# A change to a kernel

A Trainium2 kernel in raw Bass. Each change is traced through the code before it is run; then its result is given, and at the end why.

## The inputs

From the reference program:

~~~python
kernel_name = 'mk_pixart_resid_d4_seqx_r8_13fe7b'
~~~

The reference program's inputs, by name, type and shape:

~~~text
x: float32 [2, 512, 128]
ctx_1024: float32 [2, 77, 128]
condB_tau: float32 [2]
fside_BxS2_0: float32 [2, 77]
condB_pt: float32 [2]
_lenS2: int32 [2]
L0_xcond_Wq: float32 [128, 128]
L0_xcond_bq: float32 [128]
L0_xcond_Wk: float32 [128, 128]
L0_xcond_bk: float32 [128]
L0_xcond_Wv: float32 [128, 128]
L0_xcond_bv: float32 [128]
L0_xcond_Wo: float32 [128, 128]
L0_xcond_bo: float32 [128]
L0_ffn_Wr: float32 [128, 8]
L0_ffn_W1: float32 [8, 128, 512]
L0_ffn_b1: float32 [8, 512]
L0_ffn_W2: float32 [8, 512, 128]
L0_ffn_b2: float32 [8, 128]
L1_xcond_Wq: float32 [128, 128]
L1_xcond_bq: float32 [128]
L1_xcond_Wk: float32 [128, 128]
L1_xcond_bk: float32 [128]
L1_xcond_Wv: float32 [128, 128]
L1_xcond_bv: float32 [128]
L1_xcond_Wo: float32 [128, 128]
L1_xcond_bo: float32 [128]
L1_ffn_router_w: float32 [16, 128]
L1_ffn_gate_up_proj: float32 [16, 128, 256]
L1_ffn_down_proj: float32 [16, 128, 128]
L1_ffn_shared_gate_w: float32 [512, 128]
L1_ffn_shared_up_w: float32 [512, 128]
L1_ffn_shared_down_w: float32 [128, 512]
L2_xcond_W_a: float32 [128, 128]
L2_xcond_W_c: float32 [128, 256]
L2_ffn_sg: float32 [352, 128]
L2_ffn_su: float32 [352, 128]
L2_ffn_sd: float32 [128, 352]
L2_ffn_rg: float32 [7, 352, 128]
L2_ffn_ru: float32 [7, 352, 128]
L2_ffn_rd: float32 [7, 128, 352]
L2_ffn_wr: float32 [7, 128]
L2_ffn_rb: float32 [7]
L3_xcond_Wq: float32 [128, 128]
L3_xcond_bq: float32 [128]
L3_xcond_Wk: float32 [128, 128]
L3_xcond_bk: float32 [128]
L3_xcond_Wv: float32 [128, 128]
L3_xcond_bv: float32 [128]
L3_xcond_Wo: float32 [128, 128]
L3_xcond_bo: float32 [128]
L3_ffn_wqkv: float32 [2, 128, 1536]
L3_ffn_q_scale: float32 [2, 64]
L3_ffn_k_scale: float32 [2, 64]
L3_ffn_wo: float32 [2, 512, 128]
L3_ffn_ln_g: float32 [2, 128]
L3_ffn_ln_b: float32 [2, 128]
L3_ffn_w1: float32 [2, 128, 682]
L3_ffn_b1: float32 [2, 682]
L3_ffn_w2: float32 [2, 341, 128]
L3_ffn_b2: float32 [2, 128]
~~~

## The kernel

This version passes the check below. Parts that the changes do not touch are left out, as marked.

~~~python
from contextlib import ExitStack
import numpy as np
import concourse.bass as bass
from concourse import mybir
F32 = mybir.dt.float32
F32R = mybir.dt.float32r
BF16 = mybir.dt.bfloat16
U32 = mybir.dt.uint32
I32 = mybir.dt.int32
ACT = mybir.ActivationFunctionType
ALU = mybir.AluOpType
AX = mybir.AxisListType
P = 128
B = 2
S = 512
T = B * S
NT = T // P
HT = NT // B
L = 77
EPS = 1e-5
H = 16
DK = P // H
G = 4
HG = H // G
GW = HG * L
NC = -(-H * L // P)
VW = H * (DK + 1)
VG = B * NC // 4
# ... lines 29 to 31 left out
LH = 8
# ... lines 33 to 39 left out
C_ID = 0
C_KM = C_ID + P
C_DM = C_KM + HG
C_VM = C_DM + 2
# ... lines 44 to 47 left out
NCONST = C_MS + P + WIN
V_BQ = 0
V_BK = V_BQ + 3 * G
V_BV = V_BK + 3 * G
# ... lines 52 to 63 left out
NVEC = V_QS + DEPTH * 4 * LD
NROW = 3 * P
# ... lines 66 to 76 left out
        self.engine, self.semaphore, self.value = engine, semaphore, 0
# ... lines 78 to 82 left out
def build(nc, d, out, stages):
    plans, n_ring = moe_plan()
    ctx = ExitStack()
    with ctx:
# ... lines 87 to 90 left out
        ps = ctx.enter_context(nc.psum_tensor("ps", [P, 8, S], F32))
        bank = [ps[:, i, :] for i in range(8)]
        x = sb("x", [P, NT, P])
        xn = sb("xn", [P, NT, P])
        x_hi = sb("x_hi", [P, T], F32R)
        x_lo = sb("x_lo", [P, T], F32R)
        cst = sb("cst", [P, NCONST])
        vec = sb("vec", [P, NVEC])
        ident = cst[:, C_ID:C_ID + P]
        stats = sb("stats", [P, NT, 12])
        mv = sb("mv", [P, NT, 2])
        ve = sb("ve", [P, NT])
        rstd = sb("rstd", [P, NT])
        mhalf = sb("mhalf", [P, 16])
        gate = sb("gate", [P, 3, S])
# ... lines 106 to 109 left out
        ytmp = sb("ytmp", [P, 2, S])
# ... lines 111 to 114 left out
        rows = sb("rows", [1, NROW], F32, early)
        ones = sb("ones", [1, P], F32, early)
        aw = sb("aw", [P, 3, 1024], F32, early)
        ctxT = sb("ctxT", [P, B * L], F32, early)
        ctx_rep = sb("ctx_rep", [P, B, NC * P], F32, early)
        wq_hi = sb("wq_hi", [P, G * 96], F32R, early)
        wq_lo = sb("wq_lo", [P, G * 96], F32R, early)
        wo_hi = sb("wo_hi", [P, P], F32R, early)
        wo_lo = sb("wo_lo", [P, P], F32R, early)
        tau_s = sb("tau_s", [P, B * L], F32, early)
# ... lines 125 to 128 left out
        k_f = sb("k_f", [96, G, B * L], F32, early)
        k_x = sb("k_x", [96, G, B * L], F32R, early)
        k_st = sb("k_st", [P, B, G, GW], F32R, early)
        v_bd = sb("v_bd", [P, B * NC, H, DK + 1], F32, early)
        brow = sb("brow", [1, P], F32, early)
# ... lines 134 to 144 left out
        qs = sb("qs", [P, G, T], F32R, att)
        e_sb = sb("e_sb", [P, 2, NC * P], F32, att)
        pT = sb("pT", [P, 2, NC * P], F32, att)
        mx = sb("mx", [P, 2, H], F32, att)
        rsum = sb("rsum", [P, 2, H], F32, att)
# ... lines 150 to 208 left out
        o_hi = sb("o_hi", [P, 2, INNER], F32R, late)
        o_lo = sb("o_lo", [P, 2, INNER], F32R, late)
        late.close()
        s = {n: sem(n) for n in (
            "ld_cst", "ld_x", "ld_ctx", "ld_aw", "ld_aw_more", "ld_rw", "ld_l2", "ld_w0", "ld_w1", "ld_w2", "ld_row", "ld_w3", "ld_rope",
            "stored",
# ... lines 215 to 221 stand in the diff
            "clo_ready", "t_ps", "tanh_ready",
            "lg_ps", "rt_sub", "rt_exp", "cw_ready", "cT_ps", "cT_ready", "cb_ready",
            "whi_ready", "wlo_ready", "hid_ps", "scaled", "gate_ready", "prod_ready", "ahi_ready", "alo_ready",
            "out_ps", "y_taken", "acc_added", "yT_ps",
            "w3hi_ready", "w3lo_ready", "rope_ready", "q3_ps", "k3_ps", "v3_ps", "sq_ready", "v3_ready", "rot_ready", "kr_ready",
            "ssq_ready", "qk_ready", "qkT_ps", "qkT_ready", "sim_ps", "nb_ready", "p3_ready",
# ... lines 228 to 231 left out
        ATT_HEAD = (0, 2, 6)
        MOE_HEAD = (1, 3, 5)
# ... lines 234 to 236 left out
        n_ring = sum(p["experts"] for m, p in enumerate(plans) if ("moe", m) in order)
        WIDTH = (1024, 384, 1088)
        before = {st: 2 * n for n, st in enumerate(order)}
        n_units = [len(p["units"]) for p in plans]
        unit_base = [sum(n_units[:m]) for m in range(3)] + [sum(n_units), sum(n_units) + B * CH3]
        prod_base = [0, 0, n_units[1], n_units[1] + n_units[2], n_units[1] + n_units[2] + B * CH3]
        group_base = [0, 16, 20, 36, 38]
        cb_base = [0, 8, 24]
        units_through = {}
# ... lines 246 to 251 stand in the diff
        def tiles(b):
            return range(HT * b, HT * (b + 1))
        def first_of_group(kind, e, c):
            return c == 0 and (kind != "top1" or e in (0, 4))
        def last_of_group(kind, chunks, e, c):
            return c == chunks - 1 and (kind != "top1" or e in (3, 19))
# ... lines 258 to 278 left out
        def _(sp):
            sp.dma_start(cst[:, :], d["consts"]).then_inc(s["ld_cst"], 16)
            sp.dma_start(x[:, :, :], d["x"]).then_inc(s["ld_x"], 16)
            sp.dma_start(vec[:, :], d["vec"]).then_inc(s["ld_cst"], 16)
            sp.dma_start(ctxT[:, :], d["ctxT"]).then_inc(s["ld_ctx"], 16)
            sp.dma_start(aw[:, 0, :], d["aw"][:, 0, :]).then_inc(s["ld_aw"], 16)
            sp.dma_start(ctx_rep[:, :, :], d["ctx_rep"]).then_inc(s["ld_ctx"], 16)
            sp.dma_start(rows[:, :], d["rows"]).then_inc(s["ld_ctx"], 16)
            sp.dma_start(rw[:, :], d["rw"]).then_inc(s["ld_rw"], 16)
            sp.dma_start(aw[:, 1:3, :], d["aw"][:, 1:3, :]).then_inc(s["ld_aw_more"], 16)
# ... lines 289 to 291 left out
            for n in range(n_ring):
# ... lines 293 to 296 left out
                src = d["w" + str(m)][n - plans[m]["first"]]
                sp.dma_start(w_raw[:, n % RING, 0:width], src).then_inc(s_w[n % RING], 16)
# ... lines 299 to 316 left out
        def _(pe):
# ... lines 318 to 321 left out
            def turn_x(ln, jx, b):
                pe.wait_ge(s["xn_ready"], 2 * ln + b + 1)
                for k, t in enumerate(tiles(b)):
                    last = pe.transpose(bank[6 + b][:, k * P:(k + 1) * P], xn[:, t, :], ident)
                last.then_inc(s["xT_ps"], 1)
            def head(ln, jx):
                for b in range(B):
                    turn_x(ln, jx, b)
            def attention(i):
                j = ATT_HEAD[i]
                if i == 0:
                    pe.wait_ge(s["ld_cst"], 32)
                    pe.wait_ge(s["ld_ctx"], 48)
                    pe.wait_ge(s["pool_set"], 2)
                else:
                    pe.wait_ge(s["x_added"], before[("att", i)])
                pe.wait_ge(s["ld_aw" if i == 0 else "ld_aw_more"], 16)
                for g in range(G):
# ... lines 340 to 360 stand in the diff
                    pe.wait_ge(s["xlo_ready"], 2 * j + b + 1)
                    for g in range(G):
                        if b == 1:
                            pe.wait_ge(s["q_lo"], 8 * i + g + 1)
                        w = slice(96 * g, 96 * g + 96)
                        three(bank[g][0:96, :], wq_hi[:, w], wq_lo[:, w], half(x_hi, b), half(x_lo, b))\
                            .then_inc(s["q_ps"], 1)
                def scores(t):
                    pe.wait_ge(s["q_lo"], 8 * i + (8 if t >= HT or t == 0 else 4))
                    if t == 0:
                        pe.wait_ge(s["k_ready"], i + 1)
# ... lines 372 to 374 left out
                    for g in range(G):
                        last = pe.matmul(bank[g][:, 0:GW], qs[:, g, t * P:(t + 1) * P], k_st[:, t // HT, g, :],
# ... lines 377 to 388 left out
                def values(t):
                    pe.wait_ge(s["pt_ready"], 3 * (NT * i + t) + 3)
                    if t == 0:
                        pe.wait_ge(s["v_ready"], VG * (i + 1))
                    if t > 0:
                        pe.wait_ge(s["on_ready"], NT * i + t)
                    for c in range(NC):
                        last = pe.matmul(bank[7][:, 0:VW], pT[:, t % 2, c * P:(c + 1) * P],
                                         v_bd[:, (t // HT) * NC + c, :, :].rearrange("p h d -> p (h d)"),
                                         start=(c == 0), stop=(c == NC - 1))
                    last.then_inc(s["pv_ps"], 1)
                def turn_out(b):
# ... lines 401 to 403 left out
                    for k, t in enumerate(tiles(b)):
                        last = pe.transpose(bank[6][:, k * P:(k + 1) * P], on[:, t, :], ident)
                    last.then_inc(s["oT_ps"], 1)
                def project(b):
                    pe.wait_ge(s["oT_lo_ready"], 2 * i + b + 1)
                    pe.wait_ge(s["brow_ready"], i + 1)
                    for k in range(HT):
                        c = slice(k * P, (k + 1) * P)
                        pe.matmul(bank[6][:, c], ones[:, :], brow[:, :], start=True, stop=False)
                        last = three(bank[6][:, c], oT_hi[:, c], oT_lo[:, c], wo_hi[:, :], wo_lo[:, :], start=False)
# ... lines 414 to 426 left out
            def feed_forward(kind, m, jx, units, chunks, hid_w, out_w):
                lag, ub, gb = LAG[kind], unit_base[m], group_base[m]
                for n in range(len(units) + lag):
                    if n < len(units):
                        e, b, c = units[n]
                        r = rows_of(kind, c)
                        if kind == "geglu":
                            pe.wait_ge(s["xlo_ready"], 2 * jx + b + 1)
                            if n == 2:
                                turn_x(m + 5, jx, 1)
# ... lines 437 to 443 left out
                        for up in range(1 if kind == "gelu" else 2):
                            h, lo = hid_w(e, c, up)
                            last = three(bank[2 + 2 * (n % 3) + up][0:r, :], h, lo, half(x_hi, b), half(x_lo, b))
                        last.then_inc(s["hid_ps"], 1)
                    if n == 2 and kind != "geglu":
                        pe.wait_ge(s["cw_ready"], m + 1)
                        ne = 16 if kind == "top1" else 8
                        for hb in range(B):
                            for k, t in enumerate(tiles(hb)):
# ... lines 453 to 470 left out
            def routed(m):
                p = plans[m]
                kind, jx = p["kind"], MOE_HEAD[m]
                head(jx, jx)
                ne, r0 = ((8, 0), (16, 8), (8, 24))[m]
                pe.wait_ge(s["xlo_ready"], 2 * jx + 2)
                pe.wait_ge(s["rw_ready"], 1)
                for t in range(NT):
                    c = slice(t * P, (t + 1) * P)
                    last = three(bank[0][:, t * ne:(t + 1) * ne], x_hi[:, c], x_lo[:, c],
# ... lines 481 to 489 left out
                feed_forward(kind, m, jx, p["units"], p["chunks"], hid_w, out_w)
                for b in range(B):
# ... lines 492 to 498 left out
                    if kind == "top1":
                        for k in range(HT):
                            last = pe.transpose(bank[4 + b][:, k * P:(k + 1) * P], ytmp[:, b, k * P:(k + 1) * P], ident)
                    last.then_inc(s["yT_ps"], 1)
            def l2_attention():
# ... lines 504 to 506 left out
                pe.matmul(bank[4][:, 0:B * L], l2w[:, 0:P], ctxT[:, :], start=True, stop=True).then_inc(s["m_ps"], 1)
                head(j, j)
                pe.wait_ge(s["m_ready"], 1)
                for b in range(B):
                    pe.wait_ge(s["xlo_ready"], 2 * j + b + 1)
# ... lines 512 to 530 left out
            def local(layer):
                m = 3 + layer
                ja, jf = 7 + 2 * layer, 8 + 2 * layer
                for b in range(B):
                    pe.wait_ge(s["x_added"], before[("loc", layer)] - (B - 1 - b if layer else 0))
                    if layer == 0:
                        pe.wait_ge(s["xn_ready"], 2 * 7 + b + 1)
# ... lines 538 to 541 left out
                def proj(t, what):
                    c = slice(t * P, (t + 1) * P)
                    if what == 0:
                        pe.wait_ge(s["xlo_ready"], 2 * ja + (2 if t >= HT or t == 0 else 1))
# ... lines 546 to 627 left out
                def shift(b):
# ... lines 629 to 631 left out
                    pe.matmul(bank[6 + b][:, 0:HT * 64], cst[:, C_SH:C_SH + P], x[:, HT * b:HT * b + HT, 64:P],
                              start=True, stop=False)
                    pe.matmul(bank[6 + b][:, 64:HT * 64], cst[:, C_SE:C_SE + P], x[:, HT * b:HT * b + HT - 1, 64:P],
# ... lines 635 to 686 left out
        def _(act):
            step = Count(act, s["act_step"])
            def split_w(n):
# ... lines 690 to 693 left out
                act.activation(w_hi[:, n % RING, 0:WIDTH[m]], w_raw[:, n % RING, 0:WIDTH[m]], ACT.Copy)\
                    .then_inc(s["whi_ready"], 1)
            def head(jx):
                for b in range(B):
                    act.wait_ge(s["xT_ps"], 2 * jx + b + 1)
                    act.activation(half(x_hi, b), bank[6 + b], ACT.Copy).then_inc(s["xhi_ready"], 1)
            def split_w3(layer, part):
                w = (slice(0, 3 * INNER), slice(3 * INNER, L3W))[part]
                act.wait_ge(s["ld_w3"], 32 * (layer + 1))
# ... lines 703 to 708 stand in the diff
                    act.wait_ge(s["q_ps"], 8 * i + n + 1)
                    if n == 0:
                        act.wait_ge(s["pool_set"], 3 + i)
                    act.activation(half(qs[0:96, g, :], b), bank[g][0:96, :], ACT.Identity,
                                   bias=vec[0:96, V_BQ + G * i + g:V_BQ + G * i + g + 1]).then_inc(s["q_hi"], 1)
                def out_hi(b):
# ... lines 715 to 717 left out
                    act.activation(oT_hi[:, :], bank[6], ACT.Copy).then_inc(s["oT_hi_ready"], 1)
                for t in range(NT):
                    act.wait_ge(s["sub_done"], NT * i + t + 1)
                    act.activation(e_sb[:, t % 2, 0:H * L], e_sb[:, t % 2, 0:H * L], ACT.Exp).then_inc(s["exp_done"], 1)
# ... lines 722 to 727 left out
                    for k in range(3):
# ... lines 729 to 731 left out
                        act.activation(pT[:, t % 2, 4 * k * P:4 * k * P + w], bank[4 + n % 2][:, 0:w], ACT.Copy)\
                            .then_inc(s["pt_ready"], 1)
                out_hi(1)
            def take_h(layer, b):
                jf = 8 + 2 * layer
                act.wait_ge(s["xT_ps"], 2 * jf + b + 1)
                act.activation(ytmp[:, b, :], bank[6 + b], ACT.Identity, bias=vec[:, V_LB + layer:V_LB + layer + 1],
                               scale=vec[:, V_LG + layer:V_LG + layer + 1]).then_inc(s["hF_ready"], 1)
                act.wait_ge(s["hF_ready"], 2 * layer + b + 1)
                act.activation(half(x_hi, b), ytmp[:, b, :], ACT.Copy).then_inc(s["xhi_ready"], 1)
            def feed_forward(kind, m, units):
                ub, pb = unit_base[m], prod_base[m]
                for n in range(len(units) + 1):
                    if kind == "geglu" and n == 2:
                        take_h(m - 3, 1)
                    if n < len(units):
# ... lines 748 to 762 left out
                        src = gate[0:r, g % 3, :] if routed_top1 else bank[2 + 2 * (n % 3)][0:r, :]
                        if kind == "gelu":
                            act.activation(gate[:, g % 3, :], src, ACT.Gelu,
                                           bias=vec[:, V_B1 + 4 * e + c:V_B1 + 4 * e + c + 1]).then_inc(s["gate_ready"], 1)
                        elif kind == "geglu":
                            v = V_B1G + (m - 3) * CH3 + c
                            act.activation(gate[:, g % 3, :], src, ACT.Gelu, bias=vec[:, v:v + 1]).then_inc(s["gate_ready"], 1)
                        else:
                            act.activation(gate[0:r, g % 3, :], src, ACT.Silu).then_inc(s["gate_ready"], 1)
                    if kind != "gelu" and n >= 1:
# ... lines 773 to 777 left out
                        act.activation(a_hi[0:r, (ub + u) % UB, :], prod[0:r, (ub + u) % 3, :], ACT.Copy)\
                            .then_inc(s["ahi_ready"], 1)
                    if n == 2 and kind != "geglu":
                        ne = 16 if kind == "top1" else 8
                        for hb in range(B):
                            act.wait_ge(s["cT_ps"], 2 * m + hb + 1)
                            act.activation(half(cT[0:ne, :], hb), bank[hb][0:ne, :], ACT.Copy).then_inc(s["cT_ready"], 1)
# ... lines 785 to 787 left out
            def routed(m):
                head(MOE_HEAD[m])
# ... lines 790 to 796 left out
            def l2_attention():
                head(L2_HEAD)
# ... lines 799 to 802 left out
                for b in range(B):
                    act.wait_ge(s["al_ps"], b + 1)
                    act.activation(alT[:, b, :], bank[2 + b][0:L, :], ACT.Copy).then_inc(s["alT_ready"], 1)
                    act.wait_ge(s["c_ps"], b + 1)
                    act.activation(c_hi[:, b, :], bank[4 + b], ACT.Copy).then_inc(s["chi_ready"], 1)
# ... lines 808 to 810 left out
            def local(layer):
                m, ja, jf = 3 + layer, 7 + 2 * layer, 8 + 2 * layer
                if layer == 0:
                    act.wait_ge(s["x_added"], before[("loc", 0)])
                    act.activation(kept[:, :, :], x[:, :, :], ACT.Copy).then_inc(s["kept"], 1)
                for b in range(B):
                    act.wait_ge(s["xT_ps"], 2 * ja + b + 1)
                    act.activation(x_hi[0:64, b * S:(b + 1) * S], bank[6 + b][0:64, :], ACT.Copy)
                    act.activation(x_hi[64:P, b * S + 1:(b + 1) * S], bank[6 + b][64:P, 0:S - 1], ACT.Copy)\
                        .then_inc(s["xhi_ready"], 1)
# ... lines 821 to 826 left out
                def take_v(t):
                    act.wait_ge(s["v3_ps"], n0 + t + 1)
                    act.activation(v_all[:, t, :], bank[6], ACT.Copy).then_inc(s["v3_ready"], 1)
                def take_qk(t, what):
                    act.wait_ge(s["qkT_ps"], 2 * (n0 + t) + what + 1)
                    src = bank[5].rearrange("p (c n) -> p c n", c=4)
                    if what:
                        act.activation(kT[:, :, t * P:(t + 1) * P], src, ACT.Copy).then_inc(s["qkT_ready"], 1)
# ... lines 835 to 837 left out
                    act.activation(qT[0:LD, t % 2, 0:LH:2, :], src[0:LD], ACT.Copy)
                    act.activation(qT[LD:P, t % 2, 1:LH:2, :], src[LD:P], ACT.Copy).then_inc(s["qkT_ready"], 1)
# ... lines 840 to 852 left out
                def take_p(q):
# ... lines 854 to 858 left out
                    src = bank[3].rearrange("p (h k n) -> p h k n", h=2, k=2)[:, :, blk, :]
                    act.activation(pT3[:, 1, :, :].rearrange("p (h k) n -> p h k n", h=2)[:, :, blk, :], src, ACT.Copy)\
                        .then_inc(s["pT3_odd"], 1)
                def out_hi(t):
# ... lines 863 to 865 left out
                    act.activation(o_hi[:, t % 2, :], bank[5], ACT.Copy).then_inc(s["ohi_ready"], 1)
# ... lines 867 to 907 left out
        def _(pool):
            step = Count(pool, s["pool_step"])
            def split_w(n):
# ... lines 911 to 913 left out
                pool.tensor_tensor(w_lo[:, n % RING, w], w_raw[:, n % RING, w], w_hi[:, n % RING, w].bitcast(F32),
                                   ALU.subtract).then_inc(s["wlo_ready"], 1)
            def norm(ln, halves=range(B)):
                for b in halves:
                    pool.wait_ge(s["ve_ready"], 2 * ln + b + 1)
                    pool.tensor_tensor(rstd[:, HT * b:HT * b + HT], ve[:, HT * b:HT * b + HT], mhalf[:, 0:HT], ALU.pow)\
                        .then_inc(s["rstd_ready"], 1)
            def split_w3(layer, part):
# ... lines 922 to 924 left out
                pool.tensor_tensor(lo, w3_raw[:, w], hi.bitcast(F32), ALU.subtract)\
                    .then_inc(s["w3lo_ready"], 1)
            def attention(i):
                if i > 0:
                    pool.wait_ge(s["x_added"], before[("att", i)])
                step.done(pool.memset(e_sb[:, :, H * L:NC * P], 0.0))
                step.wait()
# ... lines 932 to 937 stand in the diff
            def routed(m):
                p = plans[m]
                kind, gb, cb = p["kind"], group_base[m], cb_base[m]
                norm(MOE_HEAD[m])
                skip = {"gelu": 0, "top1": 4, "top2": 1}[kind]
                def weights_of(e):
                    w = e - skip
# ... lines 945 to 957 left out
                def add(e, b):
                    pool.wait_ge(s["y_taken"], gb + 2 * e + b + 1)
                    pool.tensor_tensor(half(acc, b), half(acc, b), ytmp[:, b, :], ALU.add).then_inc(s["acc_added"], 1)
                for e in range(p["experts"]):
# ... lines 962 to 965 left out
                    if kind != "top1" and e - 1 >= 1:
                        add(e - 1, 0)
                        add(e - 1, 1)
                    if e + 1 >= skip and e + 1 < p["experts"]:
                        weights_of(e + 1)
                if kind != "top1":
                    add(p["experts"] - 1, 0)
                    add(p["experts"] - 1, 1)
            def local(layer):
# ... lines 975 to 981 left out
                for t in range(NT):
# ... lines 983 to 988 left out
                    step.done(pool.tensor_tensor(qk[:, t % 2, :, :], r1[:, :, :], r2[:, :, :], ALU.add))
                    step.wait()
                    k = qk[:, t % 2, 1, :].rearrange("p (h d) -> p h d", h=LH)
                    pool.tensor_tensor(k, k, rn[:, t % 2, LH:2 * LH].unsqueeze(2).to_broadcast([P, LH, LD]), ALU.mult)\
# ... lines 993 to 998 left out
                if layer == 1:
                    pool.wait_ge(s["xn_ready"], 2 * 9 + 2)
                    pool.wait_ge(s["kept"], 1)
                    pool.tensor_tensor(x[:, :, :], x[:, :, :], kept[:, :, :], ALU.add).then_inc(s["kept_added"], 1)
# ... lines 1003 to 1009 left out
        def _(dve):
            step = Count(dve, s["dve_step"])
            def then(instruction):
                step.done(instruction)
                step.wait()
            def split_low(dst, full, upper):
                return dve.tensor_tensor(dst, full, upper.bitcast(F32), ALU.subtract)
            def statistics(b):
                for t in tiles(b):
                    last = dve.bn_stats(stats[:, t, 0:6], x[:, t, :])
                then(last)
            def variance(b, width):
                for t in tiles(b):
                    last = dve.bn_aggr(mv[:, t, :], stats[:, t, 0:width])
# ... lines 1024 to 1042 stand in the diff
                    dve.bn_stats(stats[:, t, 0:6], x[:, t, 0:64])
                    last = dve.bn_stats(stats[:, t, 6:12], bank[6 + b][:, 64 * k:64 * k + 64])
                then(last)
                variance(b, 12)
            def shifted_norm(layer, b):
                dve.wait_ge(s["rstd_ready"], 2 * (8 + layer) + b + 1)
                for k, t in enumerate(tiles(b)):
                    dve.tensor_scalar(xn[:, t, 0:64], x[:, t, 0:64], mv[:, t, 0:1], rstd[:, t:t + 1],
                                      ALU.subtract, ALU.mult)
                    last = dve.tensor_scalar(xn[:, t, 64:P], bank[6 + b][:, 64 * k:64 * k + 64], mv[:, t, 0:1],
                                             rstd[:, t:t + 1], ALU.subtract, ALU.mult)
                last.then_inc(s["xn_ready"], 1)
            def shifted_low(layer, b):
                dve.wait_ge(s["xhi_ready"], 2 * (8 + 2 * layer) + b + 1)
                split_low(half(x_lo, b), ytmp[:, b, :], half(x_hi, b)).then_inc(s["xlo_ready"], 1)
            def x_tiles(b):
# ... lines 1059 to 1097 stand in the diff
                    q = half(qs[64:96, g, :], b)
                    dve.scalar_tensor_tensor(out=q, in0=bank[g][64:96, :], scalar=vec[64:96, V_BQ + G * i + g:V_BQ + G * i + g + 1],
                                             in1=q.bitcast(F32), op0=ALU.add, op1=ALU.subtract).then_inc(s["q_lo"], 1)
                def maximum(t):
                    n = NT * i + t
                    sp_ = ps[:, 0:4, 0:GW].rearrange("p g (j k) -> p g j k", j=HG)
                    m = mx[:, t % 2, :].rearrange("p (g j) -> p g j", g=G)
# ... lines 1105 to 1108 left out
                    dve.tensor_tensor(e_sb[:, t % 2, 0:H * L].rearrange("p (g j k) -> p g j k", g=G, j=HG), sp_,
                                      m.unsqueeze(3).to_broadcast([P, G, HG, L]), ALU.subtract).then_inc(s["sub_done"], 1)
                def normalise(t):
                    dve.wait_ge(s["pv_ps"], NT * i + t + 1)
                    o = bank[7][:, 0:VW].rearrange("p (h d) -> p h d", h=H)
                    then(dve.reciprocal(rsum[:, t % 2, :], o[:, :, DK]))
                    dve.tensor_tensor(on[:, t, :].rearrange("p (h d) -> p h d", h=H), o[:, :, 0:DK],
                                      rsum[:, t % 2, :].unsqueeze(2).to_broadcast([P, H, DK]), ALU.mult)\
                        .then_inc(s["on_ready"], 1)
                def out_lo(b):
                    dve.wait_ge(s["oT_hi_ready"], 2 * i + b + 1)
                    split_low(oT_lo[:, :], bank[6], oT_hi[:, :]).then_inc(s["oT_lo_ready"], 1)
                def add(b):
                    dve.wait_ge(s["ao_ps"], 2 * i + b + 1)
                    dve.tensor_tensor(x_tiles(b), x_tiles(b), bank[6], ALU.add).then_inc(s["x_added"], 1)
                for t in range(NT):
# ... lines 1125 to 1129 left out
                    if t == 6:
                        add(0)
                normalise(NT - 1)
                out_lo(1)
                add(1)
                dve.wait_ge(s["x_added"], before[("att", i)] + 2)
            def feed_forward(kind, m, units, chunks):
                ub, pb, gb = unit_base[m], prod_base[m], group_base[m]
                lag = LAG[kind]
                def lower(u, full):
                    r = rows_of(kind, units[u][2])
                    k = (ub + u) % UB
                    split_low(a_lo[0:r, k, :], full[0:r, (ub + u) % 3, :], a_hi[0:r, k, :]).then_inc(s["alo_ready"], 1)
                def take_y(e, b):
                    g = group_of(kind, e, b)
                    u = max(n for n, (ee, bb, c) in enumerate(units) if (ee, bb) == (e, b))
                    dve.wait_ge(s["out_ps"], ub + u + 1)
                    w = e - {"gelu": 0, "top1": 4, "top2": 1, "geglu": 0}[kind]
                    if kind == "geglu":
                        v = V_B23 + m - 3
                        i_ = dve.tensor_scalar(half(acc, b), bank[b], vec[:, v:v + 1], None, ALU.add)
                    elif kind == "top1":
                        i_ = dve.tensor_copy(half(acc, b) if e < 4 else ytmp[:, b, :], bank[b])
                    elif w < 0:
                        i_ = dve.tensor_copy(half(acc, b), bank[b])
                    else:
# ... lines 1156 to 1158 left out
                        dst = half(acc, b) if e == 0 else ytmp[:, b, :]
                        if kind == "gelu":
                            i_ = dve.scalar_tensor_tensor(out=dst, in0=bank[b], scalar=vec[:, V_B2 + e:V_B2 + e + 1],
                                                          in1=half(cB[:, w % 2, :], b), op0=ALU.add, op1=ALU.mult)
                        else:
                            i_ = dve.tensor_tensor(dst, bank[b], half(cB[:, w % 2, :], b), ALU.mult)
                    i_.then_inc(s["y_taken"], 1)
                for n in range(len(units) + lag + 1):
# ... lines 1167 to 1173 left out
                    if kind == "gelu":
                        if n < len(units):
# ... lines 1176 to 1179 left out
                            then(dve.tensor_copy(a_hi[:, g % UB, :], gate[:, g % 3, :]))
                            lower(n, gate)
                        continue
                    if kind == "top1" and n < len(units) and units[n][0] >= 4:
# ... lines 1184 to 1188 left out
                        dve.tensor_tensor(gate[:, (ub + n) % 3, :], bank[2 + 2 * (n % 3)], half(cB[:, w % 2, :], b), ALU.mult)\
                            .then_inc(s["scaled"], 1)
                    u = n - 1 if kind == "top1" else n
                    if 0 <= u < len(units):
# ... lines 1193 to 1198 left out
                        dst, gt = prod[0:r, g % 3, :], gate[0:r, g % 3, :]
                        if kind == "geglu":
                            v = V_B1A + (m - 3) * CH3 + c
                            i_ = dve.scalar_tensor_tensor(out=dst, in0=up, scalar=vec[:, v:v + 1], in1=gt,
                                                          op0=ALU.add, op1=ALU.mult)
                        else:
                            i_ = dve.tensor_tensor(dst, gt, up, ALU.mult)
# ... lines 1206 to 1210 left out
            def route(m):
# ... lines 1212 to 1215 left out
                every = lambda v, n: v.unsqueeze(2).to_broadcast([P, NT, n])
                index = cst[:, C_IO:C_IO + cols].unsqueeze(1).to_broadcast([P, NT, cols])
# ... lines 1218 to 1221 left out
                else:
                    if m == 2:
                        rb = vec[:, V_RB:V_RB + 8].unsqueeze(1).to_broadcast([P, NT, 8])
                        then(dve.tensor_tensor(lg[:, :, 0:8], logits, rb, ALU.add))
# ... lines 1226 to 1228 left out
                    dve.tensor_tensor(lg[:, :, 0:ne], logits[:, :, 0:ne], every(sm[:, 0, :], ne), ALU.subtract)\
                        .then_inc(s["rt_sub"], 1)
                    dve.wait_ge(s["rt_exp"], m + 1)
                    then(dve.tensor_reduce(sm[:, 1, :], lg[:, :, 0:ne], AX.X, ALU.add))
                    then(dve.reciprocal(sm[:, 2, :], sm[:, 1, :]))
                    then(dve.tensor_tensor(pr[:, :, 0:ne], lg[:, :, 0:ne], every(sm[:, 2, :], ne), ALU.mult))
# ... lines 1235 to 1277 left out
            def l2_attention():
# ... lines 1279 to 1286 left out
                split_low(m_lo[:, :, 0:L], m_ps, m_hi[:, :, 0:L]).then_inc(s["m_ready"], 1)
# ... lines 1288 to 1290 left out
                for b in range(B):
# ... lines 1292 to 1294 left out
                    src = bank[b][:, 0:HT * 78].rearrange("p (t k) -> p t k", t=HT)[:, :, 0:L]
# ... lines 1296 to 1298 left out
                    dve.tensor_tensor(z, z, every(l2m[:, 0, ts]), ALU.subtract).then_inc(s["s_sub"], 1)
                dve.wait_ge(s["gauss_ready"], 1)
                for b in range(B):
# ... lines 1302 to 1307 left out
                    dve.tensor_tensor(z2, z2, row(gauss[:, b, :]), ALU.mult).then_inc(s["al_ready"], 1)
                for b in range(B):
                    dve.wait_ge(s["chi_ready"], b + 1)
                    split_low(c_lo[:, b, :], bank[4 + b], c_hi[:, b, :]).then_inc(s["clo_ready"], 1)
                for b in range(B):
                    dve.wait_ge(s["tanh_ready"], b + 1)
                    dve.tensor_tensor(x_tiles(b), x_tiles(b), th[:, b, :], ALU.add).then_inc(s["x_added"], 1)
                dve.wait_ge(s["x_added"], before[("l2x", 0)] + 2)
            def local(layer):
# ... lines 1317 to 1324 left out
                if layer == 0:
                    dve.wait_ge(s["kept"], 1)
                    for b in range(B):
                        dve.wait_ge(s["rstd_ready"], 2 * 7 + b + 1)
# ... lines 1329 to 1331 left out
                        last.then_inc(s["xn_ready"], 1)
# ... lines 1333 to 1338 left out
                for b in range(B):
# ... lines 1340 to 1342 left out
                    dve.wait_ge(s["xhi_ready"], 2 * ja + b + 1)
                    split_low(x_lo[0:64, c0:c0 + S], bank[6 + b][0:64, :], x_hi[0:64, c0:c0 + S])
                    split_low(x_lo[64:P, c0 + 1:c0 + S], bank[6 + b][64:P, 0:S - 1], x_hi[64:P, c0 + 1:c0 + S])\
                        .then_inc(s["xlo_ready"], 1)
# ... lines 1347 to 1349 left out
                def rotate(t, what):
# ... lines 1351 to 1353 left out
                    src = bank[6 + what].rearrange("p (h d) -> p h d", h=LH)
# ... lines 1355 to 1358 left out
                    dve.tensor_tensor(r2[:, what, :].rearrange("p (h a d) -> p h a d", h=LH, a=2), swapped,
                                      sn.rearrange("p (a d) -> p a d", a=2).unsqueeze(1).to_broadcast([P, LH, 2, LD // 2]),
                                      ALU.mult).then_inc(s[("rot_ready", "kr_ready")[what]], 1)
# ... lines 1362 to 1393 left out
                def out_lo(t):
                    dve.wait_ge(s["ohi_ready"], n0 + t + 1)
                    split_low(o_lo[:, t % 2, :], bank[5], o_hi[:, t % 2, :]).then_inc(s["olo_ready"], 1)
                def add(t):
                    dve.wait_ge(s["o3_out"], n0 + t + 1)
                    dve.tensor_tensor(x[:, t, :], x[:, t, :], bank[7][:, 0:P], ALU.add).then_inc(s["x3_added"], 1)
# ... lines 1400 to 1406 left out
                for q in range(4 * NT):
# ... lines 1408 to 1412 left out
                    if q % 2 == 0:
# ... lines 1414 to 1417 left out
                        src = bank[2].rearrange("p (h k n) -> p h k n", h=2, k=2)[:, :, blk, :]
# ... lines 1419 to 1448 left out
                for b in range(B):
                    dve.wait_ge(s["yT_ps"], 2 * m + b + 1)
                    dve.tensor_tensor(x_tiles(b), x_tiles(b), bank[2 + b], ALU.add).then_inc(s["x_added"], 1)
                dve.wait_ge(s["x_added"], before[("loc", layer)] + 2)
            dve.wait_ge(s["ld_cst"], 32)
# ... lines 1454 to 1466 left out
            for what, i in order:
                if (what, i) == ("moe", 0):
                    dve.wait_ge(s["ld_rw"], 16)
                    then(dve.tensor_copy(rw_hi[:, :], rw[:, :]))
                    split_low(rw_lo[:, :], rw[:, :], rw_hi[:, :]).then_inc(s["rw_ready"], 1)
                {"att": attention, "moe": routed, "l2x": lambda i: l2_attention(), "loc": local}[what](i)
                if what == "att" and i == 0:
# ... lines 1474 to 1486 left out
                    dve.tensor_tensor(gauss[:, :, :], gauss[:, :, :], gauss[:, :, :], ALU.mult).then_inc(s["gauss_d2"], 1)
# ... lines 1488 to 1520 left out
def lay_out(a):
# ... lines 1522 to 1528 left out
    rep[:, :, :H * L] = np.tile(cT, (1, 1, H))
# ... lines 1530 to 1532 left out
    aw = np.zeros((P, 3, 1024), f)
    vec = np.zeros((P, NVEC), f)
    rows = np.zeros((1, NROW), f)
# ... lines 1536 to 1619 left out
~~~

## The check

Each version is built for the chip and then run in the instruction-level simulator with its race detector on. The run must end, and the outputs must be finite and agree with the reference within bounds. A version can fail by a data race, a semaphore race, a deadlock, NaN or inf, wrong values, a read of memory that it has not written, or a refusal by the build. The simulator fills memory that was never written with NaN and refuses most reads of bytes that still belong to an earlier tile.

## Change 1, to the kernel above

~~~diff
--- before.py
+++ after.py
@@ -215,7 +215,7 @@
             "dve_step", "act_step", "pool_step",
             "pool_set", "gauss_d2", "gauss_ready", "rw_ready",
             "ve_ready", "rstd_ready", "xn_ready", "xT_ps", "xhi_ready", "xlo_ready",
-            "k_ps", "k_ready", "v_ps", "v_ready", "brow_ps", "brow_ready", "wsplit",
+            "k_ps", "k_ready", "v_ps", "v_taken", "v_ready", "brow_ps", "brow_ready", "wsplit",
             "q_ps", "q_hi", "q_lo", "score_ps", "sub_done", "exp_done", "pt_ps", "pt_ready", "pv_ps", "on_ready",
             "oT_ps", "oT_hi_ready", "oT_lo_ready", "ao_ps", "x_added",
             "m_ps", "m_ready", "s_ps", "s_sub", "s_exp", "al_ready", "al_ps", "alT_ready", "c_ps", "chi_ready",
@@ -246,6 +246,8 @@
         for m, p in enumerate(plans):
             for e in range(p["experts"]):
                 units_through[p["first"] + e] = unit_base[m] + (e + 1) * B * p["chunks"]
+        V_BANK = (0, 1, 2, 3, 7)
+        v_stage = [ytmp[:, 0, :], ytmp[:, 1, :], gate[:, 0, :], gate[:, 1, :], gate[:, 2, :]]
         LAG = {"gelu": 2, "top1": 3, "top2": 2, "geglu": 2}
         def half(t, b):
             return t[:, b * S:(b + 1) * S]
@@ -340,21 +342,16 @@
                     last = pe.matmul(bank[4 + g // 3][0:96, (g % 3) * B * L:(g % 3 + 1) * B * L],
                                      aw[:, i, 384 + 96 * g:480 + 96 * g], ctxT[:, :], start=True, stop=True)
                 last.then_inc(s["k_ps"], 1)
+                pe.matmul(bank[5][0:1, 2 * P:3 * P], vec[:, V_BV + i:V_BV + i + 1], aw[:, i, 896:1024],
+                          start=True, stop=True).then_inc(s["brow_ps"], 1)
                 for vg in range(VG):
-                    bk = (6, 7, 4, 5, 6)[vg]
-                    if vg in (2, 3):
-                        pe.wait_ge(s["k_ready"], i + 1)
-                    if vg == 4:
-                        pe.wait_ge(s["v_ready"], VG * i + 1)
                     for q in range(4):
                         c = 4 * vg + q
-                        last = pe.matmul(bank[bk][:, q * P:(q + 1) * P],
+                        last = pe.matmul(bank[V_BANK[vg]][:, q * P:(q + 1) * P],
                                          ctx_rep[:, c // NC, (c % NC) * P:(c % NC + 1) * P],
                                          aw[:, i, 768:896], start=True, stop=True)
                     last.then_inc(s["v_ps"], 1)
-                pe.wait_ge(s["v_ready"], VG * i + 2)
-                pe.matmul(bank[7][0:1, 0:P], vec[:, V_BV + i:V_BV + i + 1], aw[:, i, 896:1024],
-                          start=True, stop=True).then_inc(s["brow_ps"], 1)
+                pe.wait_ge(s["v_taken"], VG * (i + 1))
                 head(j, j)
                 pe.wait_ge(s["wsplit"], i + 1)
                 for b in range(B):
@@ -703,6 +700,9 @@
                 act.activation(w3_parts(layer, w.start, w.stop - w.start)[0], w3_raw[:, w], ACT.Copy)\
                     .then_inc(s["w3hi_ready"], 1)
             def attention(i):
+                for vg in range(VG):
+                    act.wait_ge(s["v_ps"], VG * i + vg + 1)
+                    act.activation(v_stage[vg], bank[V_BANK[vg]], ACT.Copy).then_inc(s["v_taken"], 1)
                 head(ATT_HEAD[i])
                 for n in range(2 * G):
                     b, g = divmod(n, G)
@@ -932,6 +932,16 @@
                 pool.memset(qs[96:P, :, :].bitcast(F32), 1.0).then_inc(s["pool_set"], 1)
                 pool.wait_ge(s["pool_set"], 3 + i)
                 norm(ATT_HEAD[i])
+                if i == 0:
+                    pool.wait_ge(s["ld_cst"], 32)
+                for vg in range(VG):
+                    pool.wait_ge(s["v_taken"], VG * i + vg + 1)
+                    src = v_stage[vg].rearrange("p (c h d) -> p c h d", c=4, h=H)
+                    m = cst[:, C_VM + 4 * vg * H:C_VM + 4 * (vg + 1) * H].rearrange("p (c h) -> p c h", c=4)
+                    for q in range(4):
+                        last = pool.tensor_tensor(v_bd[:, 4 * vg + q, :, 0:DK], src[:, q, :, :],
+                                                  m[:, q, :].unsqueeze(2).to_broadcast([P, H, DK]), ALU.mult)
+                    last.then_inc(s["v_ready"], 1)
                 if i == 2 and ("loc", 0) in order:
                     split_w3(0, 0)
                     split_w3(0, 1)
@@ -1024,19 +1034,23 @@
                 then(last)
                 dve.tensor_scalar(ve[:, HT * b:HT * b + HT], mv[:, HT * b:HT * b + HT, 1], EPS, None, ALU.add)\
                     .then_inc(s["ve_ready"], 1)
+            def normal(ln, b):
+                dve.wait_ge(s["rstd_ready"], 2 * ln + b + 1)
+                for t in tiles(b):
+                    last = dve.tensor_scalar(xn[:, t, :], x[:, t, :], mv[:, t, 0:1], rstd[:, t:t + 1],
+                                             ALU.subtract, ALU.mult)
+                last.then_inc(s["xn_ready"], 1)
+            def low(jx, b):
+                dve.wait_ge(s["xhi_ready"], 2 * jx + b + 1)
+                split_low(half(x_lo, b), bank[6 + b], half(x_hi, b)).then_inc(s["xlo_ready"], 1)
             def head(ln, jx):
                 for b in range(B):
                     statistics(b)
                     variance(b, 6)
                 for b in range(B):
-                    dve.wait_ge(s["rstd_ready"], 2 * ln + b + 1)
-                    for k, t in enumerate(tiles(b)):
-                        last = dve.tensor_scalar(xn[:, t, :], x[:, t, :], mv[:, t, 0:1], rstd[:, t:t + 1],
-                                                 ALU.subtract, ALU.mult)
-                    last.then_inc(s["xn_ready"], 1)
-                for b in range(B):
-                    dve.wait_ge(s["xhi_ready"], 2 * jx + b + 1)
-                    split_low(half(x_lo, b), bank[6 + b], half(x_hi, b)).then_inc(s["xlo_ready"], 1)
+                    normal(ln, b)
+                for b in range(B):
+                    low(jx, b)
             def shifted_statistics(layer, b):
                 dve.wait_ge(s["shift_ps"], 2 * layer + b + 1)
                 for k, t in enumerate(tiles(b)):
@@ -1059,39 +1073,42 @@
                 return x[:, HT * b:HT * b + HT, :].rearrange("p t d -> p (t d)")
             def attention(i):
                 w = aw[:, i, :]
-                dve.wait_ge(s["ld_aw" if i == 0 else "ld_aw_more"], 16)
-                dve.tensor_copy(wq_hi[:, :], w[:, 0:384])
-                then(dve.tensor_copy(wo_hi[:, :], w[:, 896:1024]))
-                split_low(wq_lo[:, :], w[:, 0:384], wq_hi[:, :])
-                split_low(wo_lo[:, :], w[:, 896:1024], wo_hi[:, :]).then_inc(s["wsplit"], 1)
-                dve.wait_ge(s["k_ps"], i + 1)
-                for g in range(G):
-                    last = dve.scalar_tensor_tensor(
-                        out=k_f[:, g, :], in0=bank[4 + g // 3][0:96, (g % 3) * B * L:(g % 3 + 1) * B * L],
-                        scalar=vec[0:96, V_BK + G * i + g:V_BK + G * i + g + 1], in1=tau_s[0:96, :],
-                        op0=ALU.add, op1=ALU.mult)
-                then(last)
-                then(dve.tensor_copy(k_x[:, :, :], k_f[:, :, :]))
-                then(split_low(k_x[32:64, :, :], k_f[32:64, :, :], k_x[32:64, :, :]))
-                for g in range(G):
-                    src = k_x[:, g, :].bitcast(F32).rearrange("p (b k) -> p b k", b=B)
-                    last = dve.tensor_tensor(
-                        k_st[0:96, :, g, :].rearrange("p b (j k) -> p b j k", j=HG),
-                        src.unsqueeze(2).to_broadcast([96, B, HG, L]),
-                        cst[0:96, C_KM:C_KM + HG].unsqueeze(1).unsqueeze(3).to_broadcast([96, B, HG, L]), ALU.mult)
-                last.then_inc(s["k_ready"], 1)
-                for vg in range(VG):
-                    dve.wait_ge(s["v_ps"], VG * i + vg + 1)
-                    src = bank[(6, 7, 4, 5, 6)[vg]].rearrange("p (c h d) -> p c h d", c=4, h=H)
-                    m = cst[:, C_VM + 4 * vg * H:C_VM + 4 * (vg + 1) * H].rearrange("p (c h) -> p c h", c=4)
-                    for q in range(4):
-                        last = dve.tensor_tensor(v_bd[:, 4 * vg + q, :, 0:DK], src[:, q, :, :],
-                                                 m[:, q, :].unsqueeze(2).to_broadcast([P, H, DK]), ALU.mult)
-                    last.then_inc(s["v_ready"], 1)
-                dve.wait_ge(s["brow_ps"], i + 1)
-                dve.tensor_tensor(brow[:, :], bank[7][0:1, 0:P], rows[0:1, i * P:(i + 1) * P], ALU.add)\
-                    .then_inc(s["brow_ready"], 1)
-                head(ATT_HEAD[i], ATT_HEAD[i])
+                jh = ATT_HEAD[i]
+                def keys_full():
+                    dve.wait_ge(s["ld_aw" if i == 0 else "ld_aw_more"], 16)
+                    dve.tensor_copy(wq_hi[:, :], w[:, 0:384])
+                    then(dve.tensor_copy(wo_hi[:, :], w[:, 896:1024]))
+                    split_low(wq_lo[:, :], w[:, 0:384], wq_hi[:, :])
+                    split_low(wo_lo[:, :], w[:, 896:1024], wo_hi[:, :]).then_inc(s["wsplit"], 1)
+                    dve.wait_ge(s["k_ps"], i + 1)
+                    for g in range(G):
+                        last = dve.scalar_tensor_tensor(
+                            out=k_f[:, g, :], in0=bank[4 + g // 3][0:96, (g % 3) * B * L:(g % 3 + 1) * B * L],
+                            scalar=vec[0:96, V_BK + G * i + g:V_BK + G * i + g + 1], in1=tau_s[0:96, :],
+                            op0=ALU.add, op1=ALU.mult)
+                    then(last)
+                def keys_stacked():
+                    then(dve.tensor_copy(k_x[:, :, :], k_f[:, :, :]))
+                    then(split_low(k_x[32:64, :, :], k_f[32:64, :, :], k_x[32:64, :, :]))
+                    for g in range(G):
+                        src = k_x[:, g, :].bitcast(F32).rearrange("p (b k) -> p b k", b=B)
+                        last = dve.tensor_tensor(
+                            k_st[0:96, :, g, :].rearrange("p b (j k) -> p b j k", j=HG),
+                            src.unsqueeze(2).to_broadcast([96, B, HG, L]),
+                            cst[0:96, C_KM:C_KM + HG].unsqueeze(1).unsqueeze(3).to_broadcast([96, B, HG, L]), ALU.mult)
+                    last.then_inc(s["k_ready"], 1)
+                    dve.wait_ge(s["brow_ps"], i + 1)
+                    dve.tensor_tensor(brow[:, :], bank[5][0:1, 2 * P:3 * P], rows[0:1, i * P:(i + 1) * P], ALU.add)\
+                        .then_inc(s["brow_ready"], 1)
+                for b in range(B):
+                    statistics(b)
+                    variance(b, 6)
+                keys_full()
+                for b in range(B):
+                    normal(jh, b)
+                low(jh, 0)
+                keys_stacked()
+                low(jh, 1)
                 for n in range(2 * G):
                     b, g = divmod(n, G)
                     dve.wait_ge(s["q_hi"], 8 * i + n + 1)
~~~

### Trace

1. Hunks in order.
   - Semaphore list: adds `v_taken`.
   - Constants: adds `V_BANK = (0, 1, 2, 3, 7)` and `v_stage`, five 512-column views of `ytmp` and `gate`.
   - PE: moves the brow matmul to `bank[5][0:1, 256:384]`, directly after the key matmuls. Values go to banks 0-3 and 7. The `k_ready` and `v_ready` waits there are replaced by one `v_taken` wait.
   - ACT: five copies from PSUM to `v_stage`.
   - Pool: masked multiplies into `v_bd`, now the incrementer of `v_ready`.
   - DVE helpers: `head` is split into `normal` and `low`.
   - DVE attention: order becomes statistics, `keys_full`, `normal`, `low(0)`, `keys_stacked` with brow, `low(1)`.

2. Counts. NC = ceil(1232/128) = 10 and VG = 2*10//4 = 5, so `V_BANK` and `v_stage` have the right five entries. For i=0, `v_ps` runs 1..5, `v_taken` 1..5 and `v_ready` 1..5. For i=2 they run 11..15. PE waits `VG * (i + 1)` = 5, 10, 15, and `values(0)` waits `v_ready` for the same numbers. The last group, vg=4, has c = 16..19, the end of `B * NC` = 20. The counts agree.

3. Could the V matmuls overwrite a live bank? For i>0 PE first waits `x_added` at `before[("att", i)]`, which follows the previous stage's residual add. At vg=4 bank 7 is written, and `turn_x` for b=1 also writes bank 7, but `pe.wait_ge(s["v_taken"], VG * (i + 1))` stands between. The b=0 q matmuls into banks 0-3 are behind the same wait. Closed by that wait.

4. Are `ytmp` and `gate` free when ACT stages into them? ACT waits `v_ps`, which PE raises only after `x_added`. That follows `yT_ps`; the expert sums feeding it are ordered before, `acc_added` being raised by Pool after reading `ytmp`. For top1 PE's own transposes of `ytmp` end in `yT_ps`. Later writers of `gate` in the next stage follow hidden-unit matmuls, after this attention's `x_added`, which follows `values` and so `v_ready`. No overlap appears there.

5. New Pool operands: `src` is SBUF, the mask is `cst`, the output is `v_bd` in SBUF. The Trainium skill's PSUM page bars GpSimd from PSUM, and none of these is PSUM. `cst` is covered at i=0 by `pool.wait_ge(s["ld_cst"], 32)`. The earlier fills counted by `pool_set` are ordered through Pool's own `pool.wait_ge(s["pool_set"], 3 + i)`. At i>0 the old `v_bd` readers on PE precede the next `v_ps`. Legal and ordered.

6. Does the new order form a cycle? DVE statistics need x. The pre-loop DVE lines after `ld_cst` are left out; the old attention and `head` contained no `ld_x` wait either, and none was removed. Pool's `norm` precedes its V loop, so `rstd_ready` does not depend on V. DVE `keys_full` needs `ld_aw` or `ld_aw_more`, and `k_ps`. `normal` raises `xn_ready`; PE reaches `head` once ACT has made its five copies, which need only PE. ACT then does `head`, giving `xhi_ready` for `low(0)`. `keys_stacked` needs `brow_ps`, issued early. `low(1)` raises `xlo_ready` to 2j+2. PE's b=1 q matmuls wait on that and on `q_lo`, whose first increments need no b=1 q matmul. `scores(0)` waits `k_ready`, raised before DVE's q loop. Every wait has a producer ahead of it.

7. Are banks 4 and 5 reused too early, now that PE no longer waits `k_ready` before the values? Values no longer go there. The next writers are the probability transposes behind `bank[4 + n % 2]`. They need exponentials, which need `sub_done`, raised by DVE in `maximum` after the key reads and after the brow read. The later side is closed.

8. The earlier side: what orders the brow write against the key reads? `last.then_inc(s["k_ps"], 1)` is on the key matmul for g=3, written to `bank[4 + 3 // 3]` = bank 5, columns 0:154, partitions 0:96. The following PE instruction writes `bank[5][0:1, 2 * P:3 * P]` without a wait. DVE passes `dve.wait_ge(s["k_ps"], i + 1)` and reads bank 4 for g=0..2, then `bank[5][0:96, 0:154]` for g=3. No wait on `brow_ps` precedes that read; `dve.wait_ge(s["brow_ps"], i + 1)` stands later, in `keys_stacked`. PE waits on nothing from DVE before the brow matmul. The pair is unordered.

9. Do disjoint columns excuse it? Columns 256:384 and 0:154 do not overlap in bytes, so the values are not damaged by addressing. `start=True` clears only written-bits, and the key groups are finished. The Trainium skill's PSUM page states, however, that a TensorE write and a VectorE read in one bank and one 32-partition quadrant collide even at disjoint columns, and that guarding must be by bank and quadrant. Partition 0 lies in quadrant 0, which the read covers. The removed code put brow in bank 7 after `pe.wait_ge(s["v_ready"], VG * i + 2)`, which that new placement loses.

10. Timing of the pair: at i=0 DVE may sit at `k_ps`, read bank 4 three times first, and reach bank 5 after a short brow matmul has ended. At i=1 DVE spends time in statistics first. An actual same-cycle meeting is therefore unlikely, though no semaphore excludes it. A detector that judges ordering by bank reports it on every schedule; one that judges by bytes or by simultaneous access may not.

11. Remaining DVE moves: `k_f` is finished by `then(last)` before `keys_stacked`. `rows` is covered by `brow_ps`, since PE waited `ld_ctx >= 48`. `x_lo` half 0 is read by PE only after `xlo_ready`.

12. Weighing: counts, staging and waiting graph hold. The one fault is the bank 5 pair of steps 8 and 9, unordered in each of the three attentions. The forecast is a PSUM bank conflict reported as a data race, with real doubt because the bytes are disjoint and the times probably apart.

Verdict before the run: it fails with a data race (chance of passing: 45 in 100).

### Result

The version failed with a data race.

~~~text
PsumBankConflict: PSUM bank conflict (core 0): DVE READ(ps) and the earlier PE WRITE(ps) both use PSUM bank 5, partitions 0-31, and nothing orders them: the earlier instruction is PE instruction #5 and engine DVE is only synchronized with PE instructions through #4.
Prior Instruction I-157 :  PE Matmult out=[dt.float32@ps_set+2816:[[4096, 1], [1, 128]]] in=[dt.float32@aw_set+896:[[3072, 128], [1, 128]], dt.float32@vec_set+24:[[915, 128], [1, 1]]] start_tensor_calc=True stop_tensor_calc=True tile_size=(128, 32) tile_position=(0, 0)  update:S[brow_ps]++1
Current Instruction I-7649 : DVE TensorScalarPtr out=[dt.float32@k_f_set+462:[[616, 96], [1, 154]]] in=[dt.float32@ps_set+2560:[[4096, 96], [1, 154]], dt.float32@vec_set+15:[[915, 96], [1, 1]], dt.float32@tau_s_set:[[154, 96], [1, 154]]] op0=AluOpType.add reverse0=False op1=AluOpType.mult reverse1=False apply_transpose=False is_tensor_scalar_addr=False is_scalar_tensor_tensor=True is_tensor_tensor_scan=False negate_second_output=False  update:S[dve_step]++1
~~~

## Trying a fix

Step 8 found this: I-157 is the brow matmul, PE #5, and I-7649 is the g=3 key read of bank 5 in `keys_full`, synchronized only through #4 by `k_ps`. DVE must also pass `brow_ps` before the key reads; that keeps the new placement and order.

~~~diff
--- before.py
+++ after.py
@@ -1082,4 +1082,5 @@
                     split_low(wo_lo[:, :], w[:, 896:1024], wo_hi[:, :]).then_inc(s["wsplit"], 1)
                     dve.wait_ge(s["k_ps"], i + 1)
+                    dve.wait_ge(s["brow_ps"], i + 1)
                     for g in range(G):
                         last = dve.scalar_tensor_tensor(
~~~

`brow_ps` completes after both the key and brow matmuls, so every DVE read of bank 5 in `keys_full` becomes ordered, in all three attentions. The brow matmul needs nothing from DVE, so no cycle arises, and its count of one per attention matches `i + 1`. The remaining doubt is a race hidden behind this first one, in the reuse of `ytmp` and `gate` or in the earlier statistics, where left-out lines matter. Chance of passing: 87 in 100.

The patched version passed the check.

The run confirms that with the added `brow_ps` wait the check finds no race and no deadlock; the patched version was not run on a chip. The patch cures the fault and gives up only the overlap of the bank 4 key reads with the brow matmul. The forecast's "needs nothing from DVE" is false for i>0: `pe.wait_ge(s["x_added"], before[("att", i)])` stands ahead, though it counts earlier stages and closes no cycle.

## Why change 1 failed

The rule that decides the case is bank by 32-partition quadrant, not bytes; the Trainium skill's PSUM page gives it. Before the change brow lay in bank 7, apart from the key reads in banks 4 and 5, behind `pe.wait_ge(s["v_ready"], VG * i + 2)`.

On a chip the PSUM page gives a hardware error and wrong reads if the two accesses coincide. Nothing forbade that, but whether they would coincide is not run.

The trace in hindsight. The forecast was right. Steps 8 and 9 decided it and hold for this pair. Step 8's "PE waits on nothing from DVE before the brow matmul" is too wide for i>0, where PE has waited on `x_added`, which DVE raises; that wait stands before the key matmuls and does not order the pair. The result settles the doubt left open in steps 10 and 12: the checker reported the pair by bank and by ordering, so disjoint bytes and a probable gap in time did not excuse it. Step 10's timing was a guess. Steps 4 and 7 rested partly on left-out lines, about `ytmp` and `gate` and about the transposes into banks 4 and 5; the patched version's pass shows no fault there. The trace named no second fault, and the run showed none.

To carry over. When a matmul is moved into free columns of a PSUM bank whose earlier result another engine awaits, check every 32-partition quadrant of that bank which both the matmul and the other engine's access touch. There, either that engine must wait, directly or through another engine's increment, for an increment on the moved matmul, on a later one or on an explicit drain after it, or the moved matmul must wait until that access is done. An increment on the earlier write whose columns are read does not cover a write issued after it.
